# A change to a kernel

A Trainium2 kernel in Tile for eight cores. Each change is traced through the code before it is run; then its result is given, and at the end why.

## The inputs

From the reference program:

~~~python
kernel_name = 'mk_seq_preln_d1_jaxref_r8_8f780b'
~~~

The reference program's inputs, by name, type and shape, before any split over the cores:

~~~text
L0_attn_x: bfloat16 [4, 1024, 128]
L0_attn_ln_w: bfloat16 [128]
L0_attn_ln_b: bfloat16 [128]
L0_attn_wq: bfloat16 [16, 128, 8]
L0_attn_wk: bfloat16 [16, 128, 8]
L0_attn_wv: bfloat16 [16, 128, 8]
L0_attn_wo: bfloat16 [128, 128]
L0_ffn_rw: bfloat16 [8, 128]
L0_ffn_rb: bfloat16 [8]
L0_ffn_w1: bfloat16 [8, 128, 512]
L0_ffn_b1: bfloat16 [8, 512]
L0_ffn_w2: bfloat16 [8, 512, 128]
L0_ffn_b2: bfloat16 [8, 128]
L0_ffn_sw1: bfloat16 [128, 512]
L0_ffn_sb1: bfloat16 [512]
L0_ffn_sw2: bfloat16 [512, 128]
L0_ffn_sb2: bfloat16 [128]
~~~

## The kernel

This version passes the check below. Lines that stand in the diff are not repeated here, as marked.

~~~python
from concourse import mybir, bass
F32 = mybir.dt.float32
BF = mybir.dt.bfloat16
H16 = mybir.dt.float16
U32 = mybir.dt.uint32
I32 = mybir.dt.int32
ACT = mybir.ActivationFunctionType
ALU = mybir.AluOpType
AX = mybir.AxisListType
ET = mybir.EngineType
EPS = 1e-5
CAP = 512.0
SC = 1.0 / (8.0 ** 0.5)
SLO, SHI = 1e-30, 1e30
PAY = 68
def input_shard_spec():
    return {"L0_attn_x": (("core_a", "core_b"), None, None)}
def kernel(tc, ins, outs):
    nc = tc.nc
    pid = nc.partition_id()
    par = pid % 2
    V, G, PE, S = nc.vector, nc.gpsimd, nc.tensor, nc.scalar
    with tc.tile_pool(name="sb", bufs=1) as sb, \
            tc.tile_pool(name="wk", bufs=2) as wk, \
            tc.tile_pool(name="pp", bufs=4) as ppool, \
            tc.tile_pool(name="ps", bufs=1, space=bass.MemoryType.PSUM) as ps:
        xd = ins["L0_attn_x"]
        x_k = sb.tile([128, 8, 128], BF, name="x_k")
        x_o = sb.tile([128, 4, 128], BF, name="x_o")
        x_rows = xd[0]
        x_par = x_rows.rearrange("(t p two) d -> two p t d", two=2, p=128)
        x_blk = x_rows.rearrange("(k p) d -> p k d", p=128)
        nc.sync.dma_start(out=x_k[:, 0:2], in_=x_blk[:, 0:2])
# ... lines 34 to 46 stand in the diff
        nc.sync.dma_start(out=wo_raw[:], in_=ins["L0_attn_wo"][:])
        rw_raw = sb.tile([8, 128], BF, name="rw_raw")
        nc.sync.dma_start(out=rw_raw[:], in_=ins["L0_ffn_rw"][:])
        rb_bc = sb.tile([128, 8], BF, name="rb_bc")
        nc.sync.dma_start(out=rb_bc[:], in_=ins["L0_ffn_rb"][:].rearrange("(o e) -> o e", o=1).broadcast_to([128, 8]))
        w1r = sb.tile([128, 9, 512], BF, name="w1r")
        w1l = sb.tile([128, 9, 512], BF, name="w1l")
        b1r = sb.tile([9, 512], BF, name="b1r")
        w2r = sb.tile([128, 9, 4, 128], BF, name="w2r")
        b2bc = sb.tile([128, 9, 128], BF, name="b2bc")
        nc.sync.dma_start(out=w1r[:, 0:8, :], in_=ins["L0_ffn_w1"][:].rearrange("e d f -> d e f"))
        nc.sync.dma_start(out=w1l[:, 0:8, :], in_=ins["L0_ffn_w1"][:, 127:128, :].rearrange("e o f -> o e f").broadcast_to([128, 8, 512]))
        nc.sync.dma_start(out=w1r[:, 8, :], in_=ins["L0_ffn_sw1"][:])
        nc.sync.dma_start(out=w1l[:, 8, :], in_=ins["L0_ffn_sw1"][127:128, :].broadcast_to([128, 512]))
        nc.sync.dma_start(out=b1r[0:8, :], in_=ins["L0_ffn_b1"][:])
        nc.sync.dma_start(out=b1r[8:9, :], in_=ins["L0_ffn_sb1"][:].rearrange("(o f) -> o f", o=1))
        nc.sync.dma_start(out=w2r[:, 0:8], in_=ins["L0_ffn_w2"][:].rearrange("e (p c) d -> p e c d", c=4))
        nc.sync.dma_start(out=w2r[:, 8], in_=ins["L0_ffn_sw2"][:].rearrange("(p c) d -> p c d", c=4))
        nc.sync.dma_start(out=b2bc[:, 0:8], in_=ins["L0_ffn_b2"][:].rearrange("(o e) f -> o e f", o=1).broadcast_to([128, 8, 128]))
        nc.sync.dma_start(out=b2bc[:, 8], in_=ins["L0_ffn_sb2"][:].rearrange("(o f) -> o f", o=1).broadcast_to([128, 128]))
        mhalf = sb.tile([128, 4], F32, name="mhalf")
        jmp = sb.tile([128, 128], F32, name="jmp")
        bi = sb.tile([128, 16], F32, name="bi")
        mi = sb.tile([128, 64], F32, name="mi")
        iota8 = sb.tile([128, 8], F32, name="iota8")
        id16 = sb.tile([128, 128], H16, name="id16")
        bml = sb.tile([128, 16], F32, name="bml")
        bm = sb.tile([128, 16], H16, name="bm")
# ... lines 75 to 110 stand in the diff
            V.tensor_single_scalar(m127[:, 0:1], jmp[:, 0:1], -126.5, op=ALU.is_ge)
            V.tensor_single_scalar(id32[:], jmp[:], 0.0, op=ALU.is_equal)
        def consts_f():
# ... lines 114 to 119 stand in the diff
        QBD = sb.tile([128, 4, 16, 128], H16, name="QBD")
        zx = sb.tile([128, 4, 128], F32, name="zx")
        x1 = sb.tile([128, 4, 128], F32, name="x1")
        uT = sb.tile([128, 512], H16, name="uT")
        mine = sb.tile([128, PAY], BF, name="mine")
        rwT = sb.tile([128, 8], F32, name="rwT")
        w1c = sb.tile([128, 9, 4, 128], H16, name="w1c")
        prepd = {}
        def prep_lnA(t):
            st = wk.tile([128, 2, 6], F32, name="st")
            mv = wk.tile([128, 2, 2], F32, name="mv")
            for i in range(2):
                V.bn_stats(st[:, i, :], x_k[:, 2 * t + i, :])
            for i in range(2):
                V.bn_aggr(mv[:, i, :], st[:, i, :])
            pw = wk.tile([128, 2], F32, name="pw")
            V.tensor_scalar(pw[:], mv[:, :, 1], 1.0 + EPS, EPS * EPS, ALU.mult, ALU.add)
            rs = wk.tile([128, 2], F32, name="rs")
            G.tensor_tensor(rs[:], pw[:], mhalf[:, 0:2], ALU.pow)
            prepd[t] = (mv, rs)
        def prep_lnB(t):
            mv, rs = prepd[t]
            yn = wk.tile([128, 2, 128], H16, name="yn")
            for i in range(2):
                V.tensor_scalar(yn[:, i], x_k[:, 2 * t + i, :], mv[:, i, 0:1], rs[:, i:i + 1], ALU.subtract, ALU.mult)
            prepd[t] = yn
        def prep_tr(t):
            yn = prepd[t]
            tp = ps.tile([128, 2, 128], H16, name="tp", tag="misc")
            for i in range(2):
                PE.transpose(tp[:, i, :], yn[:, i], id16[:])
            yT = wk.tile([128, 2, 128], H16, name="yT")
            V.tensor_scalar(yT[:], tp[:], ln_wb[:, 0:1], ln_wb[:, 1:2], ALU.mult, ALU.add)
# ... lines 153 to 165 stand in the diff
            qts[t] = QT
        qts = {}
        def qbd(t, h0, h1):
            V.tensor_tensor(QBD[:, t, h0:h1, :], qts[t][:].unsqueeze(1).broadcast_to([128, h1 - h0, 128]), BM[:, h0:h1, :], ALU.mult)
        def prep_v(t):
            yT = prepd[t]
# ... lines 172 to 178 stand in the diff
            for i in range(4):
                V.bn_stats(st[:, i, :], x_o[:, i, :])
            for i in range(4):
                V.bn_aggr(mv[:, i, :], st[:, i, :])
            pw = wk.tile([128, 4], F32, name="pw4")
            V.tensor_scalar(pw[:], mv[:, :, 1], EPS, None, ALU.add)
            rs = wk.tile([128, 4], F32, name="rs4")
            G.tensor_tensor(rs[:], pw[:], mhalf[:], ALU.pow)
            own["mv"], own["rs"] = mv, rs
        own = {}
        def own_z(t):
            mv, rs = own["mv"], own["rs"]
            zt = wk.tile([128, 128], F32, name="zt")
# ... lines 192 to 201 stand in the diff
            G.tensor_tensor(w1c[:, e], w1r[:, e, :].rearrange("p (f c) -> p c f", c=4),
                            w1l[:, e, :].rearrange("p (f c) -> p c f", c=4), ALU.subtract)
            if e == 0:
                G.tensor_copy(b1h[:], b1r[:].rearrange("e (f c) -> e c f", c=4))
            if e == 8:
                nc.sync.dma_start(out=w1c[127:128].rearrange("p e c f -> p e (c f)"), in_=b1h[:].rearrange("e c f -> e (c f)"))
        units = []
        for t in range(4):
            units.append((t, 2 * t, 0, False))
            units.append((t, 2 * t, 1, False))
            units.append((t, 2 * t + 1, 0, True))
            for kb in range(2 * t):
                units.append((t, kb, 0, False))
                units.append((t, kb, 1, False))
# ... lines 216 to 221 stand in the diff
                    o = sc[:, b_, :].rearrange("p (h q) -> p h q", q=64)
                else:
                    h0 = 8 * hg + 4 * b_
# ... lines 225 to 245 stand in the diff
            t, kb, hg, half = u
            if "a" not in acc:
                acc["a"] = ps.tile([128, 2, 16, 16], F32, name="acc", tag="acc")
            a = acc["a"]
            if t not in acc:
                acc[t] = True
                PE.matmul(a[:, t % 2].rearrange("p a b -> p (a b)"), lhsT=zz[:, 0:128], rhs=zz[:, 0:256], start=True, stop=False, skip_group_check=True)
            if half:
                for h in range(16):
                    PE.matmul(a[:, t % 2, h, 0:9], lhsT=p[:, h, :], rhs=VA[:, kb, h, 0:9], start=False, stop=False, skip_group_check=True)
            else:
                for k in range(8):
                    h = 8 * hg + k
                    PE.matmul(a[:, t % 2, h, 0:9], lhsT=p[:, k * 128:(k + 1) * 128], rhs=VA[:, kb, h, 0:9], start=False, stop=False, skip_group_check=True)
# ... lines 260 to 280 stand in the diff
            at = pd[t]
            atp = ps.tile([128, 128], H16, name="atp", tag="misc")
            PE.transpose(atp[:], at[:].rearrange("p h e -> p (h e)"), id16[:])
            aT = wk.tile([128, 128], H16, name="aT")
            V.tensor_copy(aT[:], atp[:])
            pd[t] = aT
        def post2(t):
            aT = pd[t]
            op = ps.tile([128, 128], F32, name="op", tag="misc")
            PE.matmul(op[:], lhsT=aT[:], rhs=wo_raw[:], start=True, stop=True)
            V.tensor_tensor(x1[:, t, :], op[:], zx[:, t, :], ALU.add)
            st = wk.tile([128, 6], F32, name="st2")
            V.bn_stats(st[:], x1[:, t, :])
            mv = wk.tile([128, 2], F32, name="mv2")
            V.bn_aggr(mv[:], st[:])
            ve = wk.tile([128, 1], F32, name="ve")
            V.tensor_scalar(ve[:], mv[:, 1:2], EPS, None, ALU.add)
            rs = wk.tile([128, 1], F32, name="rs2")
            G.tensor_tensor(rs[:], ve[:], mhalf[:, 0:1], ALU.pow)
            pd[t] = (mv, rs)
        def post2b(t):
            mv, rs = pd[t]
            u = wk.tile([128, 128], F32, name="u")
            V.tensor_scalar(u[:], x1[:, t, :], mv[:, 0:1], rs[:], ALU.subtract, ALU.mult)
            pd[t] = u
        def post3(t):
            u = pd[t]
            up = ps.tile([128, 128], F32, name="up", tag="misc")
            PE.transpose(up[:], u[:], id32[:])
            u32 = wk.tile([128, 128], F32, name="u32")
            V.tensor_copy(u32[:], up[:])
            V.tensor_scalar(uT[:, t * 128:(t + 1) * 128], u32[:], m127[:, 0:1], m127[:, 1:2], ALU.mult, ALU.add)
            pd[t] = u32
        def post4(t):
            u32 = pd[t]
            lg = ps.tile([128, 8], F32, name="lg", tag="misc")
            PE.matmul(lg[:], lhsT=u32[:], rhs=rwT[:], start=True, stop=True)
            lgs = wk.tile([128, 8], F32, name="lgs")
            V.tensor_tensor(lgs[:], lg[:], rb_bc[:], ALU.add)
            mx = wk.tile([128, 8], F32, name="mx")
            V.max(mx[:], lgs[:])
            ix = wk.tile([128, 8], U32, name="ix")
# ... lines 323 to 355 stand in the diff
            at_iter(2, rw_prep)
            at_iter(2, own_ln)
            at_iter(3, own_z, 0)
            at_iter(3, prep_lnB, 2)
            at_iter(4, prep_tr, 2)
            at_iter(4, post0, 0)
            at_iter(5, prep_qk, 2)
            at_iter(6, post1, 0)
# ... lines 364 to 369 stand in the diff
            at_iter(10, post3, 0)
            at_iter(11, post4, 0)
            at_iter(10, own_z, 1)
            at_iter(11, prep_lnA, 3)
            at_iter(12, prep_lnB, 3)
            at_iter(12, guard, 0)
            at_iter(11, post0, 1)
            at_iter(12, post1, 1)
            at_iter(13, post2, 1)
            at_iter(14, post2b, 1)
            at_iter(14, prep_tr, 3)
            at_iter(15, post3, 1)
            at_iter(16, prep_qk, 3)
            at_iter(17, qbd, 3, 0, 8)
            at_iter(18, qbd, 3, 8, 16)
            at_iter(18, prep_v, 3)
            at_iter(17, post4, 1)
            at_iter(19, guard, 1)
            at_iter(18, own_z, 2)
            at_iter(22, post0, 2)
            at_iter(23, post1, 2)
            at_iter(24, post2, 2)
            at_iter(25, post2b, 2)
            at_iter(26, post3, 2)
            at_iter(27, post4, 2)
            at_iter(28, guard, 2)
            at_iter(27, own_z, 3)
            at_iter(29, consts_f)
            for e, n in enumerate((4, 5, 9, 14, 16, 17, 19, 20, 22)):
                at_iter(n, w1_prep, e)
            N = len(units)
            prev = None
            for n, u in enumerate(units):
                p = expo(u, scs.pop(n))
                if n + 2 < N:
# ... lines 405 to 414 stand in the diff
            hsd = {}
            def ffn_hA(e, cps=(0, 1)):
                if e not in hsd:
                    hsd[e] = wk.tile([128, 4, 384], BF, name="hs", bufs=3)
                hs = hsd[e]
                for cp in cps:
                    sc = ps.tile([128, 2, 512], F32, name="sc", tag="sc", bufs=3)
                    for c in range(2):
# ... lines 423 to 529 stand in the diff
                for k in range(ne):
                    for c in range(4):
                        PE.matmul(sc[:, k, c * 128:(c + 1) * 128], lhsT=w1c[:, e + k, c, :], rhs=uT[:, 384:512], start=True, stop=True)
# ... lines 533 to 601 stand in the diff
~~~

## The check

Each version is built for the chip and then run in the instruction-level simulator with its race detector on. The run must end, and the outputs must be finite and agree with the reference within bounds. A version can fail by a data race, a semaphore race, a deadlock, NaN or inf, wrong values, a read of memory that it has not written, or a refusal by the build. The simulator fills memory that was never written with NaN and refuses most reads of bytes that still belong to an earlier tile. Tile gives a tile its slot at its first write; tiles of one tag take their slots in the order in which the code first writes them, while other ready work may be reordered; a deadlock over slots is found when the kernel is built.

## Change 1, to the kernel above

~~~diff
--- before.py
+++ after.py
@@ -34,13 +34,12 @@
         lnwb = sb.tile([128, 2], BF, name="lnwb")
         nc.scalar.dma_start(out=lnwb[:, 0:1], in_=ins["L0_attn_ln_w"][:].rearrange("(p o) -> p o", o=1))
         nc.scalar.dma_start(out=lnwb[:, 1:2], in_=ins["L0_attn_ln_b"][:].rearrange("(p o) -> p o", o=1))
+        nc.scalar.dma_start(out=x_k[:, 2:4], in_=x_blk[:, 2:4])
         wraw = {}
-        for nm, eng in (("q", nc.sync), ("k", nc.scalar), ("v", nc.sync)):
+        for nm, eng in (("q", nc.sync), ("k", nc.sync), ("v", nc.sync)):
             w = sb.tile([128, 16, 8], BF, name="wraw_" + nm)
             eng.dma_start(out=w[:], in_=ins["L0_attn_w" + nm][:].rearrange("h d e -> d h e"))
             wraw[nm] = w[:].rearrange("p h e -> p (h e)")
-            if nm == "k":
-                nc.sync.dma_start(out=x_k[:, 2:4], in_=x_blk[:, 2:4])
         nc.sync.dma_start(out=x_k[:, 4:8], in_=x_blk[:, 4:8])
         nc.sync.dma_start(out=x_o[:], in_=x_par[bass.ds(par, 1)].rearrange("o p t d -> p (o t) d"))
         wo_raw = sb.tile([128, 128], BF, name="wo_raw")
@@ -75,36 +74,39 @@
         BM = sb.tile([128, 16, 128], H16, name="BM")
         ln_wb = sb.tile([128, 2], F32, name="ln_wb")
         cm2 = sb.tile([128, 2, 64], BF, name="cm2")
-        cmask = sb.tile([128, 64], BF, name="cmask")
-        zz = sb.tile([128, 264], BF, name="zz")
+        zz = sb.tile([128, 512], BF, name="zz")
         VA = sb.tile([128, 8, 16, 10], H16, name="VA")
         pz = [sb.tile([128, 16, 128], BF, name="pz%d" % i) for i in range(2)]
         m127 = sb.tile([128, 2], F32, name="m127")
         id32 = sb.tile([128, 128], F32, name="id32")
         strict_m1 = sb.tile([128, 128], BF, name="strict_m1")
         incl_m1 = sb.tile([128, 128], BF, name="incl_m1")
+        avg = sb.tile([128, 128], BF, name="avg")
         onesb = sb.tile([128, 128], BF, name="onesb")
         smask = sb.tile([128, 8, 16], BF, name="smask")
+        idb = sb.tile([128, 128], BF, name="idb")
+        ngm = sb.tile([128, 64], BF, name="ngm")
         def consts_a():
             G.iota(bi[:], pattern=[[-8, 16]], base=0, channel_multiplier=1, allow_small_or_imprecise_dtypes=True)
             G.iota(jmp[:], pattern=[[1, 128]], base=0, channel_multiplier=-1, allow_small_or_imprecise_dtypes=True)
             G.iota(mi[:], pattern=[[2, 64]], base=0, channel_multiplier=-1, allow_small_or_imprecise_dtypes=True)
             G.iota(iota8[:], pattern=[[1, 8]], base=0, channel_multiplier=0, allow_small_or_imprecise_dtypes=True)
+            V.memset(zz[:], 0.0)
             V.memset(mhalf[:], -0.5)
             V.memset(VA[:, :, :, 8:9], 1.0)
-            V.memset(pz[0][:, :, 0:64], 0.0)
             V.tensor_single_scalar(bml[:], bi[:], 7.0, op=ALU.is_le)
             V.scalar_tensor_tensor(bm[:], bi[:], 0.0, bml[:], ALU.is_ge, ALU.mult)
+            V.tensor_single_scalar(id16[:], jmp[:], 0.0, op=ALU.is_equal)
             V.tensor_copy(BM[:, 0:8], bm[:, 0:8].unsqueeze(2).broadcast_to([128, 8, 128]))
-        def consts_b():
-            V.tensor_single_scalar(id16[:], jmp[:], 0.0, op=ALU.is_equal)
+            V.tensor_scalar(cm2[:, 0, :], mi[:], 0.0, -1e30, ALU.is_lt, ALU.mult)
+            V.tensor_scalar(cm2[:, 1, :], mi[:], -1.0, -1e30, ALU.is_lt, ALU.mult)
+            V.tensor_copy(ngm[:], cm2[:, bass.ds(par, 1), :].rearrange("p o f -> p (o f)"))
+            V.tensor_copy(idb[:], id16[:])
         def consts_c():
             V.tensor_copy(BM[:, 8:16], bm[:, 8:16].unsqueeze(2).broadcast_to([128, 8, 128]))
         def consts_d():
-            V.tensor_single_scalar(cm2[:, 0, :], mi[:], 0.0, op=ALU.is_ge)
-            V.tensor_single_scalar(cm2[:, 1, :], mi[:], -1.0, op=ALU.is_ge)
-            V.tensor_copy(cmask[:], cm2[:, bass.ds(par, 1), :].rearrange("p o f -> p (o f)"))
-            V.memset(zz[:], 0.0)
+            V.memset(pz[0][:, :, 0:64], 0.0)
+        def consts_d2():
             V.memset(pz[1][:, :, 0:64], 0.0)
         def consts_e():
             V.tensor_single_scalar(m127[:, 1:2], jmp[:, 0:1], -126.5, op=ALU.is_le)
@@ -114,6 +116,7 @@
             G.tensor_scalar(strict_m1[:], jmp[:], 0.0, 1.0, ALU.is_gt, ALU.subtract)
             G.tensor_scalar(incl_m1[:], jmp[:], 0.0, 1.0, ALU.is_ge, ALU.subtract)
             G.memset(onesb[:], 1.0)
+            G.memset(avg[:], 1.0 / 128.0)
             G.memset(smask[:], 1.0)
             G.memset(smask[:, :, 0:1], 0.0)
         KT = sb.tile([128, 1024], H16, name="KT")
@@ -153,13 +156,13 @@
             prepd[t] = yT
         def prep_qk(t):
             yT = prepd[t]
-            kq = ps.tile([128, 2, 256], F32, name="kq", tag="acc" if t == 0 else "misc")
+            kq = ps.tile([128, 2, 256], F32, name="kq", tag="misc")
             yf = yT[:].rearrange("p a b -> p (a b)")
             PE.matmul(kq[:, 0, :], lhsT=wraw["q"], rhs=yf, start=True, stop=True)
             PE.matmul(kq[:, 1, :], lhsT=wraw["k"], rhs=yf, start=True, stop=True)
             QT = wk.tile([128, 128], H16, name="QT")
             V.tensor_copy(QT[:], kq[:, 0, :].rearrange("p (i two) -> p two i", two=2)[:, bass.ds(par, 1), :].rearrange("p o i -> p (o i)"))
-            if t == 0:
+            if t <= 1:
                 S.copy(KT[:, t * 256:(t + 1) * 256], kq[:, 1, :])
             else:
                 V.tensor_copy(KT[:, t * 256:(t + 1) * 256], kq[:, 1, :])
@@ -172,7 +175,7 @@
             vp = ps.tile([128, 2, 128], F32, name="vp", tag="acc" if t == 0 else "misc")
             for j in range(2):
                 PE.matmul(vp[:, j, :], lhsT=yT[:, j, :], rhs=wraw["v"], start=True, stop=True)
-            V.tensor_copy(VA[:, 2 * t:2 * t + 2, :, 0:8], vp[:].rearrange("p j (h e) -> p j h e", e=8))
+            (S.copy if t == 0 else V.tensor_copy)(VA[:, 2 * t:2 * t + 2, :, 0:8], vp[:].rearrange("p j (h e) -> p j h e", e=8))
         def own_ln():
             st = wk.tile([128, 4, 6], F32, name="st4")
             mv = wk.tile([128, 4, 2], F32, name="mv4")
@@ -192,10 +195,8 @@
             G.tensor_scalar(zt[:], x_o[:, t, :], mv[:, t, 0:1], rs[:, t:t + 1], ALU.subtract, ALU.mult)
             G.tensor_tensor(zx[:, t, :], zt[:], x_o[:, t, :], ALU.add)
         def rw_prep():
-            idb = sb.tile([8, 8], BF, name="idb")
-            V.tensor_copy(idb[:], id16[0:8, 0:8])
             rp = ps.tile([128, 8], BF, name="rp", tag="misc")
-            PE.transpose(rp[:], rw_raw[:], idb[:])
+            PE.transpose(rp[:], rw_raw[:], idb[0:8, 0:8])
             V.tensor_copy(rwT[:], rp[:])
         b1h = sb.tile([9, 4, 128], H16, name="b1h")
         def w1_prep(e):
@@ -216,6 +217,7 @@
         def scores(u):
             t, kb, hg, half = u
             sc = ps.tile([128, 2, 512], F32, name="sc", tag="sc", bufs=3)
+            diag = kb >= 2 * t
             for b_ in range(2):
                 if half:
                     rhs = QBD[:, t, 8 * b_:8 * b_ + 8, 64:128]
@@ -225,21 +227,19 @@
                     rhs = QBD[:, t, h0:h0 + 4, :]
                     o = sc[:, b_, :].rearrange("p (h q) -> p h q", q=128)
                 PE.matmul(o, lhsT=KT[:, kb * 128:(kb + 1) * 128], rhs=rhs, start=True, stop=True)
+            if diag:
+                n = 8 if half else 4
+                for b_ in range(2):
+                    o = sc[:, b_, :].rearrange("p (h q) -> p h q", h=n)[:, :, 0:64]
+                    PE.matmul(o, lhsT=idb[:], rhs=ngm[:].unsqueeze(1).broadcast_to([128, n, 64]), start=False, stop=True, skip_group_check=True)
             return sc
         def expo(u, sc):
             t, kb, hg, half = u
+            if half:
+                S.activation(pz[t % 2][:, :, 64:128], sc[:].rearrange("p a (h q) -> p (a h) q", q=64), ACT.Exp, scale=SC)
+                return pz[t % 2]
             p = ppool.tile([128, 1024], BF, name="p")
             S.activation(p[:], sc[:].rearrange("p a b -> p (a b)"), ACT.Exp, scale=SC)
-            return p
-        def mask(u, p):
-            t, kb, hg, half = u
-            if half:
-                V.tensor_tensor(pz[t % 2][:, :, 64:128], p[:].rearrange("p (h q) -> p h q", q=64),
-                                cmask[:].unsqueeze(1).broadcast_to([128, 16, 64]), ALU.mult)
-                return pz[t % 2]
-            pv = p[:].rearrange("p (h q) -> p h q", q=128)
-            if kb == 2 * t:
-                V.tensor_tensor(pv[:, :, 0:64], pv[:, :, 0:64], cmask[:].unsqueeze(1).broadcast_to([128, 8, 64]), ALU.mult)
             return p
         acc = {}
         def av(u, p):
@@ -260,21 +260,25 @@
         pd = {}
         def post0(t):
             a = acc["a"]
-            aS = wk.tile([128, 16, 9], F32, name="aS")
-            V.tensor_copy(aS[:], a[:, t % 2, :, 0:9])
             rec = wk.tile([128, 16], F32, name="rec")
-            V.reciprocal(rec[:], aS[:, :, 8])
             at = wk.tile([128, 16, 8], H16, name="at")
-            V.tensor_tensor(at[:], aS[:, :, 0:8], rec[:].unsqueeze(2).broadcast_to([128, 16, 8]), ALU.mult)
+            if t < 3:
+                aS = wk.tile([128, 16, 9], F32, name="aS")
+                V.tensor_copy(aS[:], a[:, t % 2, :, 0:9])
+                src = aS
+            else:
+                src = a[:, t % 2]
+            V.reciprocal(rec[:], src[:, :, 8])
+            V.tensor_tensor(at[:], src[:, :, 0:8], rec[:].unsqueeze(2).broadcast_to([128, 16, 8]), ALU.mult)
             pd[t] = at
-            aSd[t] = aS
+            aSd[t] = rec
         aSd = {}
         def guard(t):
-            aS = aSd[t]
+            rec = aSd[t]
             okl = wk.tile([128, 16], F32, name="okl")
-            V.tensor_single_scalar(okl[:], aS[:, :, 8], SLO, op=ALU.is_ge)
+            V.tensor_single_scalar(okl[:], rec[:], SLO, op=ALU.is_ge)
             ok = wk.tile([128, 16], F32, name="ok")
-            V.scalar_tensor_tensor(ok[:], aS[:, :, 8], SHI, okl[:], ALU.is_le, ALU.mult)
+            V.scalar_tensor_tensor(ok[:], rec[:], SHI, okl[:], ALU.is_le, ALU.mult)
             with nc.allow_low_precision("counts up to 16 are exact in bf16"):
                 V.tensor_reduce(mine[:, 64 + t:65 + t], ok[:], AX.X, ALU.add)
         def post1(t):
@@ -323,33 +327,38 @@
             V.max_index(ix[:], mx[:], lgs[:])
             ixf = wk.tile([128, 2], F32, name="ixf")
             V.tensor_copy(ixf[:], ix[:, 0:2])
-            V.tensor_tensor(mine[:, 16 * t:16 * t + 16].rearrange("p (s e) -> p s e", s=2), iota8[:].unsqueeze(1).broadcast_to([128, 2, 8]),
+            V.tensor_tensor(mine[:, 0:64].rearrange("p (s t e) -> p s t e", s=2, t=4)[:, :, t, :], iota8[:].unsqueeze(1).broadcast_to([128, 2, 8]),
                             ixf[:].unsqueeze(2).broadcast_to([128, 2, 8]), ALU.is_equal)
         with tc.manual_schedule():
             consts_a()
+            wps = ps.tile([128, 512], F32, name="wps", tag="acc")
+            def warm(k, n=512):
+                for _ in range(k):
+                    PE.matmul(wps[:, 0:n], lhsT=zz[:, 0:128], rhs=zz[:, 0:n], start=True, stop=True)
+            warm(9)
             prep_lnA(0)
-            consts_b()
             V.tensor_copy(ln_wb[:], lnwb[:])
+            prep_lnA(1)
             prep_lnB(0)
             prep_tr(0)
+            warm(1)
+            prep_lnB(1)
             prep_qk(0)
             qbd(0, 0, 4)
             qbd(0, 4, 8)
             scs = {0: scores(units[0])}
-            prep_lnA(1)
+            prep_tr(1)
+            prep_v(0)
             consts_c()
             qbd(0, 8, 16)
             scs[1] = scores(units[1])
-            prep_v(0)
-            prep_lnB(1)
-            prep_tr(1)
-            consts_d()
             first = {t: min(i for i, u in enumerate(units) if u[0] == t) for t in range(4)}
             side = {}
             def at_iter(n, f, *a):
                 side.setdefault(n, []).append((f, a))
             at_iter(0, prep_qk, 1)
             at_iter(0, qbd, 1, 0, 8)
+            at_iter(0, consts_d)
             at_iter(1, prep_v, 1)
             at_iter(1, qbd, 1, 8, 16)
             at_iter(2, prep_lnA, 2)
@@ -364,6 +373,7 @@
             at_iter(6, qbd, 2, 0, 8)
             at_iter(7, prep_v, 2)
             at_iter(7, consts_e)
+            at_iter(3, consts_d2)
             at_iter(8, post2, 0)
             at_iter(9, post2b, 0)
             at_iter(7, qbd, 2, 8, 16)
@@ -405,10 +415,9 @@
                     scs[n + 2] = scores(units[n + 2])
                 for f, a in side.get(n, []):
                     f(*a)
-                pm = mask(u, p)
                 if prev is not None:
                     av(*prev)
-                prev = (u, pm)
+                prev = (u, p)
             av(*prev)
             M = sb.tile([128, 4, 9], F32, name="M")
             ysb = {}
@@ -423,107 +432,114 @@
                         PE.matmul(sc[:, c, 0:384], lhsT=w1c[:, e, 2 * cp + c, :], rhs=uT[:, 0:384], start=True, stop=True)
                     S.activation(hs[:, 2 * cp:2 * cp + 2, :], sc[:, :, 0:384], ACT.Gelu)
             yps = {}
-            def ymm(e):
+            def ymm(e, bias=False):
                 hs = hsd.pop(e)
                 y = ps.tile([128, 3, 128], F32, name="y", tag="acc")
+                if bias:
+                    PE.matmul(y[:], lhsT=avg[:], rhs=b2bc[:, e].unsqueeze(1).broadcast_to([128, 3, 128]), start=True, stop=False, skip_group_check=True)
                 for k in range(3):
                     for c in range(4):
-                        PE.matmul(y[:, k, :], lhsT=hs[:, c, k * 128:(k + 1) * 128], rhs=w2r[:, e, c, :], start=(c == 0), stop=(c == 3))
+                        PE.matmul(y[:, k, :], lhsT=hs[:, c, k * 128:(k + 1) * 128], rhs=w2r[:, e, c, :], start=(c == 0 and not bias), stop=(c == 3), skip_group_check=bias)
                 yps[e] = y
             def yev(e):
-                yy = sb.tile([128, 3, 128], F32, name="ysb%d" % e)
+                yy = sb.tile([128, 3, 128], BF, name="ysb%d" % e)
                 V.tensor_tensor(yy[:], yps.pop(e)[:], b2bc[:, e].unsqueeze(1).broadcast_to([128, 3, 128]), ALU.add)
                 ysb[e] = yy
-            def comb(e, t):
-                V.scalar_tensor_tensor(x1[:, t, :], ysb[e][:, t, :], M[:, t, e:e + 1], x1[:, t, :], ALU.mult, ALU.add)
+            ys = {}
+            def prod(e, split):
+                src = ysb[e] if e in ysb else yps.pop(e)
+                pr = wk.tile([128, 3, 128], BF, name="pr", bufs=4)
+                mb = M[:, :, e:e + 1]
+                if split:
+                    V.tensor_tensor(pr[:, 0:2], src[:, 0:2], mb[:, 0:2].broadcast_to([128, 2, 128]), ALU.mult)
+                    G.tensor_tensor(pr[:, 2], src[:, 2], mb[:, 2].broadcast_to([128, 128]), ALU.mult)
+                else:
+                    V.tensor_tensor(pr[:], src[:], mb[:, 0:3].broadcast_to([128, 3, 128]), ALU.mult)
+                return pr
+            def psum_add(e, pr):
+                if "s" not in ys:
+                    ys["s"] = ps.tile([128, 4, 128], F32, name="ysum", tag="misc")
+                PE.matmul(ys["s"][:, 0:3], lhsT=idb[:], rhs=pr[:], start=(e == 0), stop=(e == 8), skip_group_check=True)
             every = sb.tile([128, 8, PAY], BF, name="every")
             def exchange():
                 with tc.collective(replica_groups=[list(range(8))], shared_outs=[every[:]], sems=1) as cc:
                     (recv,) = cc.sems
                     inc = cc.remote_dma_broadcast_einops(every[:], mine[:], remote_sem=recv, repeat="R p f -> S p R f")
                     cc.wait_inc(recv, inc, acquire=[every[:]])
-            ev5 = every[:, :, 0:64].rearrange("p r (t s e) -> p r t s e", t=4, s=2)
-            E1 = ev5[:, :, :, 0, :]
-            E2 = ev5[:, :, :, 1, :]
+            evh = every[:].rearrange("p (b h) f -> p b h f", h=2)
+            def Eh(k, h):
+                return evh[:, :, h, 32 * k:32 * k + 32]
+            E1 = every[:, :, 0:32]
+            E2 = every[:, :, 32:64]
             rt = {}
-            def prefix(Ebh, key):
+            def te(x):
+                return x.rearrange("p b (t e) -> p b t e", e=8)
+            def prefix_a(A0, A1, key):
                 s1 = wk.tile([128, 8, 16], BF, name="s1")
-                s1v = s1[:].rearrange("p e (b t) -> p b t e", t=4)
-                for b_ in range(4):
-                    V.tensor_tensor(s1v[:, b_], Ebh[:, b_, 0], Ebh[:, b_, 1], ALU.add)
+                V.tensor_tensor(s1[:].rearrange("p e (b t) -> p b t e", t=4), te(A0), te(A1), ALU.add)
                 inc_ = wk.tile([128, 8, 16], BF, name="inc_")
                 V.tensor_tensor_scan(inc_[:].rearrange("p e b -> p (e b)"), smask[:].rearrange("p e b -> p (e b)"),
                                      s1[:].rearrange("p e b -> p (e b)"), 0.0, ALU.mult, ALU.add)
+                rt["s" + key] = (A0, A1, s1, inc_)
+            def prefix_b(key, total):
+                A0, A1, s1, inc_ = rt["s" + key]
+                P = ps.tile([128, 33, 8], F32, name="P" + key, tag="misc")
+                Pv = P[:, 0:32, :].rearrange("p (b h t) e -> p h b t e", b=4, h=2)
+                s1v = s1[:].rearrange("p e (b t) -> p b t e", t=4)
                 incv = inc_[:].rearrange("p e (b t) -> p b t e", t=4)
-                P = ps.tile([128, 33, 8], F32, name="P" + key, tag="misc")
-                Pv = P[:, 0:32, :].rearrange("p (b h t) e -> p b h t e", b=4, h=2)
-                PE.matmul(P[:].rearrange("p a e -> p (a e)"), lhsT=zz[:, 0:128], rhs=zz[:], start=True, stop=False, skip_group_check=True)
-                def mm(out, lhsT, rhs):
-                    PE.matmul(out, lhsT=lhsT, rhs=rhs, start=False, stop=False, skip_group_check=True)
-                for b_ in range(4):
-                    mm(Pv[:, b_, 0], strict_m1[:], s1v[:, b_])
-                    mm(Pv[:, b_, 1], strict_m1[:], Ebh[:, b_, 1])
-                    mm(Pv[:, b_, 1], incl_m1[:], Ebh[:, b_, 0])
-                    mm(Pv[:, b_, 0], onesb[:], incv[:, b_])
-                    mm(Pv[:, b_, 1], onesb[:], incv[:, b_])
-                mm(P[:, 32, :], onesb[:], inc_[:, :, 15])
+                def mm(out, lhsT, rhs, st):
+                    PE.matmul(out, lhsT=lhsT, rhs=rhs, start=st, stop=False, skip_group_check=True)
+                mm(Pv[:, 0], strict_m1[:], s1v, True)
+                mm(Pv[:, 0], onesb[:], incv, False)
+                mm(Pv[:, 1], onesb[:], incv, True)
+                mm(Pv[:, 1], strict_m1[:], te(A1), False)
+                mm(Pv[:, 1], incl_m1[:], te(A0), False)
+                if total:
+                    mm(P[:, 32, :], onesb[:], inc_[:, :, 15], True)
                 rt["P" + key] = P
-            def bh(x):
-                return x.rearrange("p (b h) t e -> p b h t e", h=2)
-            def route1a():
-                prefix(bh(E1), "1")
             def route1b():
                 P1 = rt["P1"]
-                tmp = wk.tile([128, 8, 4, 8], F32, name="tmp")
-                V.tensor_tensor(tmp[:], P1[:, 0:32, :].rearrange("p (r t) e -> p r t e", t=4), E1, ALU.mult)
-                posp = wk.tile([128, 32], F32, name="posp")
-                V.tensor_reduce(posp[:], tmp[:].rearrange("p r t e -> p (r t) e"), AX.X, ALU.add)
-                ovf = sb.tile([128, 32], F32, name="ovf")
-                V.tensor_single_scalar(ovf[:], posp[:], CAP, op=ALU.is_ge)
+                ovE = wk.tile([128, 8, 32], BF, name="ovE")
+                V.scalar_tensor_tensor(ovE[:], P1[:, 0:32, :].rearrange("p (r t) e -> p r (t e)", t=4), CAP, E1, ALU.is_ge, ALU.mult)
+                ovf = sb.tile([128, 32], BF, name="ovf")
+                with nc.allow_low_precision("sums of one-hots"):
+                    V.tensor_reduce(ovf[:], ovE[:].rearrange("p r (t e) -> p (r t) e", e=8), AX.X, ALU.add)
+                E2m = sb.tile([128, 8, 32], BF, name="E2m")
+                V.tensor_tensor(te(E2m[:]), te(E2), ovf[:].rearrange("p (r t) -> p r t", t=4).unsqueeze(3).broadcast_to([128, 8, 4, 8]), ALU.mult)
+                E2h = E2m[:].rearrange("p (b h) f -> p b h f", h=2)
+                prefix_a(E2h[:, :, 0], E2h[:, :, 1], "2")
                 used = sb.tile([128, 8], F32, name="used")
                 V.tensor_single_scalar(used[:], P1[:, 32, :], CAP, op=ALU.min)
-                E2m = sb.tile([128, 32, 8], BF, name="E2m")
-                V.tensor_tensor(E2m[:].rearrange("p (r t) e -> p r t e", t=4), E2,
-                                ovf[:].rearrange("p (r t) -> p r t", t=4).unsqueeze(3).broadcast_to([128, 8, 4, 8]), ALU.mult)
-                rt.update(ovf=ovf, used=used, E2m=E2m)
-            def route2a():
-                prefix(rt["E2m"][:].rearrange("p (b h t) e -> p b h t e", b=4, h=2), "2")
+                kp = sb.tile([128, 4, 8], F32, name="kp")
+                V.tensor_tensor(kp[:].rearrange("p t e -> p (t e)"), E1[:, bass.ds(pid, 1)].rearrange("p o f -> p (o f)"),
+                                ovE[:, bass.ds(pid, 1)].rearrange("p o f -> p (o f)"), ALU.subtract)
+                rt.update(ovf=ovf, used=used, E2m=E2m, kp=kp)
             def route2b():
-                ovf, used, E2m = rt["ovf"], rt["used"], rt["E2m"]
-                P2 = rt["P2"]
+                ovf, used, E2m, kp, P2 = rt["ovf"], rt["used"], rt["E2m"], rt["kp"], rt["P2"]
                 ow = bass.ds(pid * 4, 4)
-                e1o = wk.tile([128, 4, 8], F32, name="e1o")
-                V.tensor_copy(e1o[:], E1[:, bass.ds(pid, 1)].rearrange("p o t e -> p (o t) e"))
-                e2o = wk.tile([128, 4, 8], F32, name="e2o")
-                V.tensor_copy(e2o[:], E2m[:, ow, :])
-                oo = wk.tile([128, 4], F32, name="oo")
-                V.tensor_copy(oo[:], ovf[:, ow])
+                e2o = E2m[:, bass.ds(pid, 1)].rearrange("p o (t e) -> p (o t) e", e=8)
                 pu = wk.tile([128, 4, 8], F32, name="pu")
                 V.tensor_tensor(pu[:], P2[:, ow, :], used[:].unsqueeze(1).broadcast_to([128, 4, 8]), ALU.add)
-                V.tensor_tensor(pu[:], pu[:], e2o[:], ALU.mult)
+                V.tensor_tensor(pu[:], pu[:], e2o, ALU.mult)
                 val = wk.tile([128, 4], F32, name="val")
                 V.tensor_reduce(val[:], pu[:], AX.X, ALU.add)
                 tk = wk.tile([128, 4], F32, name="tk")
                 V.tensor_single_scalar(tk[:], val[:], CAP, op=ALU.is_lt)
-                t2 = wk.tile([128, 4], F32, name="t2")
-                V.tensor_tensor(t2[:], tk[:], oo[:], ALU.mult)
-                V.tensor_tensor(M[:, :, 8], oo[:], t2[:], ALU.subtract)
-                a1 = wk.tile([128, 4, 8], F32, name="a1")
-                V.tensor_tensor(a1[:], e1o[:], oo[:].unsqueeze(2).broadcast_to([128, 4, 8]), ALU.mult)
-                V.tensor_tensor(a1[:], e1o[:], a1[:], ALU.subtract)
-                V.tensor_tensor(e2o[:], e2o[:], t2[:].unsqueeze(2).broadcast_to([128, 4, 8]), ALU.mult)
-                V.tensor_tensor(M[:, :, 0:8], a1[:], e2o[:], ALU.add)
+                V.scalar_tensor_tensor(M[:, :, 8], val[:], CAP, ovf[:, ow], ALU.is_ge, ALU.mult)
+                m2 = wk.tile([128, 4, 8], F32, name="m2")
+                V.tensor_tensor(m2[:], e2o, tk[:].unsqueeze(2).broadcast_to([128, 4, 8]), ALU.mult)
+                V.tensor_tensor(M[:, :, 0:8], m2[:], kp[:], ALU.add)
             odst = outs[0][:].rearrange("b (t p h) d -> t p b (h d)", t=4, h=2)
             def gather(t):
                 outt = sb.tile([128, 128], BF, name="out%d" % t)
-                V.tensor_copy(outt[:], x1[:, t, :])
+                V.tensor_tensor(outt[:], ys["s"][:, t], x1[:, t, :], ALU.add)
                 al = sb.tile([128, 8, 128], BF, name="all%d" % t)
                 with tc.collective(replica_groups=[list(range(8))], shared_outs=[al[:]], sems=1) as cc:
                     (recv,) = cc.sems
                     inc = cc.remote_dma_broadcast_einops(al[:], outt[:], remote_sem=recv, repeat="R p f -> S p R f")
                     cc.wait_inc(recv, inc, acquire=[al[:]])
                 nc.sync.dma_start(out=odst[t], in_=al[:].rearrange("p (b h) d -> p b (h d)", h=2))
-            hB, yB = {}, {}
+            hB = {}
             def ffn_hB(e):
                 ne = min(2, 9 - e)
                 sc = ps.tile([128, 2, 512], F32, name="sc", tag="sc", bufs=3)
@@ -533,69 +549,91 @@
                 hs = wk.tile([128, 2, 4, 128], BF, name="hsB", bufs=3)
                 S.activation(hs[:, 0:ne].rearrange("p a c f -> p a (c f)"), sc[:, 0:ne, :], ACT.Gelu)
                 hB[e] = hs
+            prB = {}
             def ymmB(e):
                 ne = min(2, 9 - e)
-                y = ps.tile([128, 2, 128], F32, name="yB", tag=("misc", "acc")[(e // 2) % 2])
+                y = ps.tile([128, 2, 128], F32, name="yB", tag="acc")
                 hs = hB.pop(e)
+                PE.matmul(y[:, 0:ne], lhsT=avg[:], rhs=b2bc[:, e:e + ne], start=True, stop=False, skip_group_check=True)
                 for k in range(ne):
                     for c in range(4):
-                        PE.matmul(y[:, k, :], lhsT=hs[:, k, c, :], rhs=w2r[:, e + k, c, :], start=(c == 0), stop=(c == 3))
-                yB[e] = y
-            def combB(e):
-                ne = min(2, 9 - e)
-                yy = wk.tile([128, 2, 128], F32, name="yyB")
-                V.tensor_tensor(yy[:, 0:ne], yB.pop(e)[:, 0:ne], b2bc[:, e:e + ne], ALU.add)
-                for k in range(ne):
-                    V.scalar_tensor_tensor(x1[:, 3, :], yy[:, k, :], M[:, 3, e + k:e + k + 1], x1[:, 3, :], ALU.mult, ALU.add)
+                        PE.matmul(y[:, k, :], lhsT=hs[:, k, c, :], rhs=w2r[:, e + k, c, :], start=False, stop=(c == 3), skip_group_check=True)
+                pr = wk.tile([128, 2, 128], BF, name="prB")
+                V.tensor_tensor(pr[:, 0:ne], y[:, 0:ne], M[:, 3, e:e + ne].unsqueeze(2).broadcast_to([128, ne, 128]), ALU.mult)
+                prB[e] = pr
+            def addB(e):
+                for k in range(min(2, 9 - e)):
+                    PE.matmul(ys["s"][:, 3], lhsT=idb[:], rhs=prB[e][:, k], start=(e + k == 0), stop=(e + k == 8), skip_group_check=True)
             post0(3)
             ffn_hA(0)
             post1(3)
+            post2(3)
+            ffn_hA(1, (0,))
             guard(3)
-            post2(3)
-            ffn_hA(1)
-            ymm(0)
             post2b(3)
+            ffn_hA(1, (1,))
             post3(3)
-            yev(0)
-            ffn_hA(2, (0,))
             post4(3)
             exchange()
-            ffn_hA(2, (1,))
+            ymm(0)
+            yev(0)
+            ffn_hA(2)
             ymm(1)
             yev(1)
+            prefix_a(Eh(0, 0), Eh(0, 1), "1")
             ffn_hA(3)
             ymm(2)
+            prefix_b("1", True)
             yev(2)
-            route1a()
             ffn_hA(4)
+            route1b()
             ymm(3)
             yev(3)
-            route1b()
-            route2a()
             ffn_hA(5)
+            prefix_b("2", False)
             ymm(4)
+            route2b()
             yev(4)
-            route2b()
-            for e in range(6, 9):
-                ffn_hA(e)
-                ymm(e - 1)
-                yev(e - 1)
-                for ee in ((0, 1), (2, 3), (4, 5))[e - 6]:
-                    for t in range(3):
-                        comb(ee, t)
+            ffn_hA(6)
+            ymm(5)
+            yev(5)
+            prs = {}
+            for e in (0, 1):
+                prs[e] = prod(e, True)
+            ffn_hA(7)
+            ymm(6, True)
+            for e in (0, 1):
+                psum_add(e, prs[e])
+            prs[6] = prod(6, False)
+            for e in (2, 3):
+                prs[e] = prod(e, True)
+            ffn_hA(8)
+            ymm(7, True)
+            for e in (6, 2, 3):
+                psum_add(e, prs[e])
+            prs[7] = prod(7, False)
+            for e in (4, 5):
+                prs[e] = prod(e, True)
             ffn_hB(0)
-            ymm(8)
-            yev(8)
+            ffn_hB(2)
+            ymm(8, True)
+            for e in (7, 4, 5):
+                psum_add(e, prs[e])
+            prs[8] = prod(8, False)
+            ffn_hB(4)
+            ymmB(0)
+            psum_add(8, prs[8])
             for t in range(3):
-                for e in range(6, 9):
-                    comb(e, t)
                 gather(t)
-                ffn_hB(2 + 2 * t)
-                ymmB(2 * t)
-                combB(2 * t)
+            ffn_hB(6)
+            ymmB(2)
+            addB(0)
             ffn_hB(8)
+            ymmB(4)
+            addB(2)
             ymmB(6)
-            combB(6)
+            addB(4)
             ymmB(8)
-            combB(8)
+            addB(6)
+            addB(8)
             gather(3)
~~~

### Trace

**Step 1. The diff in order.**
- Loads: `x_k[:, 2:4]` moves to the scalar queue, and the k weights move to sync.
- Constants: `cmask` goes. `zz` grows to 512 columns, and `avg`, `idb` and `ngm` appear. `consts_b` folds into `consts_a`, and `consts_d2` is split off.
- `prep_qk`: `kq` is always in `misc`, and KT for t<=1 is copied by ScalarE. `prep_v(0)` evacuates by ScalarE.
- `scores` adds a mask matmul. `expo` writes `pz` directly, and `mask` goes.
- `post0`/`guard`: t=3 reads PSUM directly, and the guard tests `rec`.
- `mine` changes layout from (t s e) to (s t e).
- Prologue: `wps` in `acc`, with a new order.
- FFN tail: bias by matmul, `prod`/`psum_add`, `ysum` in `misc`, a new `prefix_a`/`prefix_b`, routing, `ymmB`/`addB`, and a new order.

**Step 2. Who writes the new constants before their readers?** `V.memset(zz[:], 0.0)` is in `consts_a`, ahead of `warm(9)`. `id16` is written from `jmp`, then `V.tensor_copy(idb[:], id16[:])`. `ngm` is copied from one plane of `cm2`, and both planes are written. `avg` is set in `consts_f` at iteration 29. Units number 3+7+11+15 = 36, so it runs, and its first reader is `ymm(6, True)`. `pz[0]` is cleared at iteration 0; its half unit is n=2 and the `av` comes at n=3. `pz[1]` is cleared at iteration 3; its half unit is n=5 and is consumed at n=6. Every reader comes later.

**Step 3. Does the additive mask equal the old one?** Old: 1 where mi>=0 (par 0) or mi>=-1 (par 1). New: `ALU.is_lt, ALU.mult` with -1e30, the complement. For `half`, `o` is 8 heads by 64, all of the bank; otherwise 4 heads by 128, columns 0:64. The first matmul of each bank has `start=True` over 512 columns, so every bit is set and `start=False` adds, as the Trainium skill's PSUM page states. `idb` transposed times `ngm` gives `ngm[key, q]`; the other products are finite zeros. Exp of about -3.5e29 is 0. `kb >= 2 * t` picks units (2t,0), (2t,1) and the half one, the same set as the old `mask`. For the half unit, `(a h) q` has a-stride 512 = 8*64, so the merged view is exact and fills `pz[:, :, 64:128]`. The masks agree.

**Step 4. Prologue slots.** The `acc` chain is `wps`, `vp`, `acc`. `warm(1)` is the last use of `wps` and precedes `prep_v(0)`. The `misc` chain is tp0, kq0, tp1, kq1; each is read out before the next first write, and kq0's readers are the V copy to `QT` and the S copy to KT. `yT` has two slots: yT0 is read by `prep_v(0)`, yT1 by iterations 0 and 1, and the third comes at iteration 4. `prep_lnA(0)` and `prep_lnA(1)` hold both `mv`/`rs` slots, and both are read before iteration 2. `scores(units[3])` at n=1 needs KT 256:512 and QBD[1, 0:8], both issued at iteration 0. Banks: sc 3*2, acc 1, misc 1, which is 8. No cycle appears.

**Step 5. `post0(3)` and the guard.** `a[:, 1]` is one PSUM input, with `rec` in SBUF beside it: legal on VectorE. `ymm(0)` takes `acc` only after those reads. `rec(0)` must live to iteration 12 while `post0(1)` runs at 11: two slots suffice. 1/sum within [1e-30, 1e30] is the same test in reverse.

**Step 6. Layout of the exchanged data.** s*32 + t*8 + e fills 0..63, and guards fill 64..67, so all 68 columns are written. `E1` is 0:32 and `E2` 32:64. `Eh(0,h)` is [128,4,32] with stride 136, and r = 2b+h matches `(b h)`. `te` gives b, t, e. `s1v` has strides 4, 1, 16; three free dims also occurred in the old `E2m` multiply. For a matmul's moving operand the SBUF page's step/count pairs have room for them. Shapes match at 128 elements each.

**Step 7. Could `prefix_b`'s several starts destroy sums?** P takes 264 fp32, one bank. h=0: start, then add. Then h=1 with `True` clears all the bits, but h=0 is finished, and only bits are cleared, not data. h=1 gets onesb*inc, strict*A1 and incl*A0. Then column 32 starts alone. The terms equal the old ones per b, and the order keeps no open group across a start.

**Step 8. Routing arithmetic.** `ovE` = (P1>=CAP)*E1 with E1 one-hot; its sum is the old `ovf`. `kp` = E1-ovE is the old a1. M8 = (val>=CAP)*ovf equals oo - tk*oo. `used` reads P1 before `prefix_b("2")` takes `misc`. `kp` has two run-time-offset inputs in one instruction; the Trainium skill does not say they are barred. Bf16 counts stay small and exact, and the bf16 reduce is under `allow_low_precision`.

**Step 9. Bias by matmul.** `avg` is 1/128, exact in bf16; 128 rows of the broadcast `b2bc` sum to b2. It starts the bank over y[:] and the rest use start False. In `ymmB`, the bias covers 0:ne and the later matmuls use `start=False`. Bits are set and sums add.

**Step 10. `ysum`.** 4*128 fp32 is exactly one bank. Order of adds: 0 (start), 1, 6, 2, 3, 7, 4, 5, 8. Then `addB(0)` with k=0 starts on column block 3 and clears the bits of 0:3. Are those finished? `psum_add(8)` and the three gather reads are issued earlier, and data survives anyway; blocks 0:3 receive nothing later. Tile serializes V reads against PE writes in the bank. `misc` has no later tile, since `yB` moved to `acc`. P2's readers in `route2b` precede `psum_add(0)`.

**Step 11. Rings.** `pr` (4): 0,1,6,2, then 3 takes 0's slot, freed by an earlier-issued `psum_add(0)`; 7 follows 1; 4 and 5 follow 6 and 2, both added; 8 follows 3. `prB` (2): `ymmB(4)` comes after `addB(0)`, `ymmB(6)` after `addB(2)`, `ymmB(8)` after `addB(4)`. `hsB` (3): hB(6) comes after `ymmB(0)`, hB(8) after `ymmB(2)`. `acc`: y(6), y(7), y(8) each have `prod` before the next, and each yB is read by its own product. All come in code order.

**Step 12. Engines in `prod`.** The split path runs for e 0..5, where `src` is `ysb` in SBUF, so GpSimd never sees PSUM. e 6..8 use V only, with one PSUM input. V and G fill all three blocks of `pr`. `ysb` in bf16 adds one rounding per expert before fp32 sums; the output is bf16, so the error is of output size.

**Step 13. Weighing.** No fault was found. The riskiest new access is the shared `ysum` bank with two starts; it is closed by `psum_add(8, prs[8])` and the gathers being issued before `addB(0)`, with a start clearing bits only. What remains is operand-form strictness (the three-free-dim moving operand, the two run-time offsets) and the bf16 tolerance. The forecast is a pass.

Verdict before the run: it passes the check (chance of passing: 84 in 100).

### Result

The version passed the check.

## Why change 1 passed

A near version read memory that it had not written, or went out of bounds:

~~~text
concourse.bass_interp.WorkerFailure: Worker process crashed during simulation: 1 (exit code 1), 2 (exit code 1), 3 (exit code 1), 4 (exit code 1), 5 (exit code 1), 6 (exit code 1), 7 (exit code 1), 8 (exit code 1)
Worker 1 raised RuntimeError: Attempt to read data for sbuf tensor idb_171 (id: 42) accessed memory that's uninitialized
(The other workers' errors are in this exception's `raised`, and on stderr.)
~~~

From that version to this one:

~~~diff
--- before.py
+++ after.py
@@ -101,8 +101,8 @@
             V.tensor_scalar(cm2[:, 0, :], mi[:], 0.0, -1e30, ALU.is_lt, ALU.mult)
             V.tensor_scalar(cm2[:, 1, :], mi[:], -1.0, -1e30, ALU.is_lt, ALU.mult)
+            V.tensor_copy(ngm[:], cm2[:, bass.ds(par, 1), :].rearrange("p o f -> p (o f)"))
+            V.tensor_copy(idb[:], id16[:])
         def consts_c():
             V.tensor_copy(BM[:, 8:16], bm[:, 8:16].unsqueeze(2).broadcast_to([128, 8, 128]))
-            V.tensor_copy(ngm[:], cm2[:, bass.ds(par, 1), :].rearrange("p o f -> p (o f)"))
-            V.tensor_copy(idb[:], id16[:])
         def consts_d():
             V.memset(pz[0][:, :, 0:64], 0.0)
@@ -227,5 +227,5 @@
                     rhs = QBD[:, t, h0:h0 + 4, :]
                     o = sc[:, b_, :].rearrange("p (h q) -> p h q", q=128)
-                PE.matmul(o, lhsT=KT[:, kb * 128:(kb + 1) * 128], rhs=rhs, start=True, stop=not diag)
+                PE.matmul(o, lhsT=KT[:, kb * 128:(kb + 1) * 128], rhs=rhs, start=True, stop=True)
             if diag:
                 n = 8 if half else 4
@@ -491,8 +491,8 @@
                     PE.matmul(out, lhsT=lhsT, rhs=rhs, start=st, stop=False, skip_group_check=True)
                 mm(Pv[:, 0], strict_m1[:], s1v, True)
-                mm(Pv[:, 1], strict_m1[:], te(A1), True)
+                mm(Pv[:, 0], onesb[:], incv, False)
+                mm(Pv[:, 1], onesb[:], incv, True)
+                mm(Pv[:, 1], strict_m1[:], te(A1), False)
                 mm(Pv[:, 1], incl_m1[:], te(A0), False)
-                mm(Pv[:, 0], onesb[:], incv, False)
-                mm(Pv[:, 1], onesb[:], incv, False)
                 if total:
                     mm(P[:, 32, :], onesb[:], inc_[:, :, 15], True)
~~~

The easiest break is `scs = {0: scores(units[0])}`. Unit 0 is (0, 0, 0), so `kb >= 2 * t` holds and its mask matmul reads `idb` and `ngm`. This call is issued before `consts_c()`. Here `V.tensor_copy(idb[:], id16[:])` and the `ngm` copy stand in `consts_a`, called first.

The near version kept both copies in `consts_c`, behind that matmul. Its message names `idb_171` as uninitialized. `ngm` was equally late, though the message does not name it. The rule comes from the check and the message: a tile that a plain matmul reads, as `idb` here, must be written before that read.

The near version's `prefix_b` held a second fault that its run never reached (not run). `mm(Pv[:, 1], strict_m1[:], te(A1), True)` came between the `True` matmul on `Pv[:, 0]` and the later `mm(Pv[:, 0], onesb[:], incv, False)`. By the Trainium skill's PSUM page, that start clears the whole bank's bits, so the later add would overwrite the `strict_m1` term. The passing version finishes `Pv[:, 0]` before the second start.

On a chip. No chip run of this version is shown, and a pass in the simulator leaves that open.

The trace in hindsight. The forecast was right. Step 2 decided it: `idb` and `ngm` are written in `consts_a`, though their first reader, `scores(units[0])`, went unnamed. Step 7 closed the `prefix_b` starts.

Step 4 is false in "needs KT 256:512": units[3] is (1, 2, 0), so it reads `KT[:, 256:384]`; 256:512 is what `prep_qk(1)` writes. Step 12 is false in "adds one rounding per expert": `ysb` serves only e 0 to 5; `pr` and `prB` are bf16 too, so for `x1[:, 0:3]` experts 6 to 8 get their rounding in `pr`.

The result settles step 13's doubts for the checker: the three-free-dim moving operand, the two run-time offsets and the bf16 tolerance.

To carry over. When a mask or bias moves into a matmul, check that its constant operands are written before the first call in the prologue. Where regions of one PSUM bank in the same quadrants accumulate separately, finish each region before another matmul with `start=True` touches that bank in those quadrants.
